# A change to a kernel

A Trainium2 kernel in raw Bass. Each change is traced through the code before it is run; then its result is given, and at the end why.

## The inputs

The reference program's inputs, by name, type and shape:

~~~text
L0_attn_x: float32 [1, 2048, 128]
L0_attn_Wq: float32 [16, 128]
L0_attn_bq: float32 [16]
L0_attn_Wk: float32 [16, 128]
L0_attn_bk: float32 [16]
L0_attn_Wv: float32 [128, 128]
L0_attn_bv: float32 [128]
L0_attn_gamma: float32 [1]
L0_ffn_gate_w: float32 [128, 64]
L0_ffn_gate_bias: float32 [64]
L0_ffn_all_gate_proj: float32 [64, 128, 96]
L0_ffn_all_up_proj: float32 [64, 128, 96]
L0_ffn_all_down_proj: float32 [64, 96, 128]
L0_ffn_sh_gate: float32 [128, 192]
L0_ffn_sh_up: float32 [128, 192]
L0_ffn_sh_down: float32 [192, 128]
L1_attn_W_off: float32 [128, 64]
L1_attn_b_off: float32 [64]
L1_attn_W_attn: float32 [128, 32]
L1_attn_b_attn: float32 [32]
L1_attn_W_out: float32 [128, 128]
L1_attn_b_out: float32 [128]
L1_ffn_gate_w: float32 [8, 128]
L1_ffn_gate_up_proj: float32 [8, 1024, 128]
L1_ffn_down_proj: float32 [8, 128, 512]
~~~

## The kernel

This version passes the check below. Parts that the changes do not touch are left out, as marked.

~~~python
import math
from contextlib import ExitStack
import concourse.bass as bass
import numpy as np
from concourse import mybir
P = 128
T = 2048
NT = T // P
BANK = 512
CH = 512
NC = T // CH
H = 8
# ... lines 13 to 16 left out
KSC = KROWS + 3
EPS = 1e-5
E0, TOP0, SCALE0 = 64, 6, 2.5
# ... lines 20 to 33 stand in the diff
        out[name] = (at, at + n)
        at += n
    return out, at
FC, NF = columns(F32_COLS)
BC, NB = columns(BF_COLS)
def constants():
# ... lines 40 to 56 left out
    ud = np.zeros((P, P))
# ... lines 58 to 70 left out
    selw, sela, selb = np.zeros((P, 2, P)), np.zeros((P, 2, P)), np.zeros((P, 4, P))
    for m in range(2):
        selw[64 + 16 * m + p // 8, m, p] = 1
        sela[32 + 16 * m + p // 8, m, p] = 1
# ... lines 75 to 87 stand in the diff
            return stack.enter_context(nc.sbuf_tensor(name, shape, dt))
        sems = {}
        def sem(name):
            if name not in sems:
                sems[name] = ctx.enter_context(nc.semaphore(name))
            return sems[name]
# ... lines 94 to 104 stand in the diff
        half = sb("half", [P, NT])
        wvt = sb("wvt", [P, P])
# ... lines 107 to 113 left out
        bol = sb("bol", [P, 2 * HP])
        wout = sb("wout", [P, P])
# ... lines 116 to 121 stand in the diff
            return CF[:, s + lo:(s + hi if hi else e)]
        def cb(name, lo=0, hi=None):
            s, e = BC[name]
            return CB[:, s + lo:(s + hi if hi else e)]
        def bank(b, n=1):
            return PS[:, b * BANK:(b + n) * BANK]
# ... lines 128 to 145 left out
        flow = ExitStack()
        PB = [sb(f"PB{i}", [P, HG, CH], f32, flow) for i in range(3)]
# ... lines 148 to 155 stand in the diff
        MK = sb("MK", [P, 2, SUB0, T], f32, moe_mem)
        SL = [sb(f"SL{i}", [P, CH], f32, moe_mem) for i in range(2)]
        SU = [sb(f"SU{i}", [P, CH], f32, moe_mem) for i in range(2)]
        HF = [sb(f"HF{i}", [P, CH], f32, moe_mem) for i in range(2)]
        top8 = sb("top8", [P, NT, 8], f32, moe_mem)
        rsum = sb("rsum", [P, NT], f32, moe_mem)
# ... lines 162 to 165 left out
        sc = sb("sc", [P, NT, E0], f32, moe_mem)
        bs = sb("bs", [P, NT, E0], f32, moe_mem)
# ... lines 168 to 173 stand in the diff
        ix = [sb(f"ix{i}", [P, NT, HP], f32, lk) for i in range(4)]
        iint = sb("iint", [P, NT, HP], mybir.dt.int32, lk)
# ... lines 176 to 181 left out
        PR = [sb(f"PR{i}", [P, T], f32, lk) for i in range(2)]
        dx = sb("dx", [P, 8], f32, lk)
# ... lines 184 to 190 stand in the diff
        N_PAIRS = len(ROUNDS) * PER_ROUND
        def pair_of(u):
# ... lines 193 to 195 left out
        def pair_banks(u):
            return bank(2 * (u % 3), 2)
        def units(slots):
# ... lines 199 to 205 stand in the diff
            m["n_body"] = len(m["body"])
            m["n_pro"] = len(m["pro"])
# ... lines 208 to 211 left out
        def _(sp):
            def load(dst, src, name="loaded"):
                sp.dma_start(dst, src).then_inc(sem(name), 16)
# ... lines 215 to 224 left out
            load(wol[:, :], a["wol"], "rest_loaded")
            load(bol[:, :], a["bol"].partition_broadcast(P), "rest_loaded")
# ... lines 227 to 244 stand in the diff
                sub, nb, npro, n = m["sub"], m["n_body"], m["n_pro"], m["halves"] // 2
                load_masks(l, 0, 0, mask_dram)
                load_masks(l, 0, 1, mask_dram)
                with sp.Fori(1, n) as it:
                    for h in range(2):
                        sp.wait_ge(sem(f"w_split{l}_{h}"), it * sub)
                        load_weights(l, it, h, weights)
                    for h in range(2):
                        sp.wait_ge(sem(f"h_ready{l}"), npro + (it - 1) * nb + (h + 1) * nb // 2)
                        load_masks(l, it, h, mask_dram)
                sp.sem_inc(sem(f"w_loaded{l}_0"), 16)
            sp.dma_start(WR[:, 2 * SUB0 - 2:2 * SUB0, :], a["wsh"]).then_inc(sem("wsh_loaded"), 16)
            load_weights(0, 0, 0, a["w0"])
            sp.wait_ge(sem("wsh_split"), 2)
            load_weights(0, 0, 1, a["w0"])
            sp.wait_ge(sem("mask_t0"), 4)
# ... lines 261 to 276 stand in the diff
        @block.tensor
        def _(pe):
            mm = nc.tensor.matmul
            ident = cf("ident")
            def transpose_norm(l):
# ... lines 282 to 288 stand in the diff
            pe.wait_ge(sem("xt_ready"), NC)
            pe.wait_ge(sem("qkv_loaded"), 64)
# ... lines 291 to 321 left out
            for tp in range(NT // 2):
                if tp >= 2:
                    pe.wait_ge(sem("bound_ready"), tp - 1)
                for tt in range(2):
                    for g in range(G):
                        for j in range(HG):
                            r = slice(32 * j, 32 * j + KROWS)
                            t = 2 * tp + tt
                            at = (4 * (tp % 2) + j) * BANK + (2 * g + tt) * P
# ... lines 331 to 339 left out
            def scores(u):
# ... lines 341 to 356 left out
            def values(u):
# ... lines 358 to 362 left out
                at = (6 + rnd % 2) * BANK
                for j in range(HG):
                    last = mm(PS[32 * j:32 * j + 32, at + q.start:at + q.stop], VS[:, n, g * HG + j, :],
                              PB[u // 2 % 3][:, 2 * (j % 2) + j // 2, q], start=(n == 0 and part == 0), stop=(n == NT - 1),
                              skip_group_check=True)
# ... lines 368 to 389 left out
            def masks_back(l, src, n):
                pe.wait_ge(sem(f"mask_ready{l}"), 1)
                for t in range(NT):
                    last = nc.tensor.transpose(PS[0:n, t * P:(t + 1) * P], src[:, t, 0:n], ident)
                last.then_inc(sem(f"mask_psum{l}"), 1)
            def moe(l):
                m = MOE[l]
                nb, npro = m["n_body"], m["n_pro"]
                gu, down_done, taken = sem(f"gu_done{l}"), sem(f"down_done{l}"), sem(f"su_done{l}")
# ... lines 399 to 409 left out
                def run(seq, base, due, it=None, first=False):
                    due = list(due)
                    for k, (slot, c) in enumerate(seq):
                        if it is not None and c == 0:
                            h, i = divmod(slot, m["sub"])
                            pe.wait_ge(sem(f"w_split{l}_{h}"), it * m["sub"] + i + 1)
                        if not (first and k < 2):
                            pe.wait_ge(taken, base + k - 1)
                        x = slice(c * CH, (c + 1) * CH)
                        for i in range(2):
                            o, w = bank(2 * (k % 2) + i), slice(i * P, (i + 1) * P)
                            mm(o, WL[:, slot, w], XH[:, x], start=True, stop=False)
                            mm(o, WH[:, slot, w], XL[:, x], start=False, stop=False)
                            last = mm(o, WH[:, slot, w], XH[:, x], start=False, stop=True)
                        last.then_inc(gu, 1)
                        due.append((slot, c))
                        if len(due) > 3:
# ... lines 427 to 441 stand in the diff
            def moe_back(l):
                for q in range(NC):
                    pe.wait_ge(sem("yt_ready"), NC * l + q + 1)
                    for t in range(4 * q, 4 * q + 4):
                        last = nc.tensor.transpose(PS[:, t * P:(t + 1) * P], YT[:, t * P:(t + 1) * P], ident)
                    last.then_inc(sem("y_psum"), 1)
# ... lines 448 to 469 left out
            for f, (kind, i) in enumerate(fills):
                base = 4 if f % 2 == 0 else 0
# ... lines 472 to 490 left out
            for t in range(NT):
                o = PS[:, 4 * BANK + t * P:4 * BANK + (t + 1) * P]
                mm(o, PR[0][:, t * P:(t + 1) * P], cw[:, :], start=True, stop=False)
                last = mm(o, PR[1][:, t * P:(t + 1) * P], cw[:, :], start=False, stop=True)
                if t % 4 == 3:
# ... lines 496 to 505 stand in the diff
            def norm_out(l):
                for q in range(NC):
                    act.wait_ge(sem("xt_psum"), NC * l + q + 1)
                    nc.scalar.copy(XT[:, q * CH:(q + 1) * CH], bank(q)).then_inc(sem("xt_ready"), 1)
            norm_out(0)
            for i in range(4):
                for step in range(2):
# ... lines 513 to 518 left out
                    nc.scalar.copy(TB[i % 3][:, :], F[i][:, :]).then_inc(sem("part_ready"), 1)
# ... lines 520 to 537 left out
            def weights_leading(slot, name):
                nc.scalar.copy(WH[:, slot, :], WR[:, slot, :]).then_inc(sem(name), 1)
# ... lines 540 to 549 left out
            def moe(l):
                m = MOE[l]
                nb, npro = m["n_body"], m["n_pro"]
                def leading(u, buf, first=False):
# ... lines 554 to 556 left out
                    nc.scalar.copy(HH[buf][:, :], HF[buf % 2][:, :]).then_inc(sem(f"hh_ready{l}"), 1)
                def run(seq, base, it=None, first=False):
                    for k in range(len(seq)):
                        act.wait_ge(sem(f"gu_done{l}"), base + k + 1)
                        if not (first and k < 2):
                            act.wait_ge(sem(f"su_done{l}"), base + k - 1)
                        A(SL[k % 2][:, :], bank(2 * (k % 2)), ACT.Silu).then_inc(sem(f"silu_done{l}"), 1)
                        if not (first and k < 1):
                            leading(base + k - 1, (k - 1) % 4, first and k < 5)
                        if it is not None:
                            for half, i, due in splits(m, k):
                                if i == 0:
                                    act.wait_ge(sem(f"w_loaded{l}_{half}"), (it + 2 - half) * 16)
# ... lines 570 to 583 stand in the diff
                for q in range(NC):
                    nc.scalar.copy(YT[:, q * CH:(q + 1) * CH], bank(4 + q)).then_inc(sem("yt_ready"), 1)
# ... lines 586 to 588 left out
            A(TS[:, :, 64:96], TS[:, :, 64:96], ACT.Exp).then_inc(sem("exps_ready"), 1)
            act.wait_ge(sem("ts_psum"), 1)
            nc.scalar.copy(TI[:, :], PS[0:64, 0:T]).then_inc(sem("ti_ready"), 1)
            nc.scalar.copy(TW[64:96, :], PS[64:96, 0:T]).then_inc(sem("ti_ready"), 1)
            for m, f in ((0, 3), (1, 8)):
                act.wait_ge(sem("expand_psum"), f)
# ... lines 595 to 607 stand in the diff
            def norm_scale(l):
                pool.wait_ge(sem("moments_ready"), l + 1)
                gp.tensor_scalar(rstd[:, :], moments[:, :, 1], EPS, None, ALU.add).then_inc(sem("var_ready"), 1)
# ... lines 611 to 616 stand in the diff
            pool.wait_ge(sem("pool_zero"), 2)
# ... lines 618 to 624 stand in the diff
                    sem(done_name), 1)
            def split_x(l):
                pool.wait_ge(sem("xt_ready"), NC * (2 * l + 2))
                gp.tensor_copy(XH[:, :], XT[:, :]).then_inc(sem("x_hi"), 1)
                pool.wait_ge(sem("x_hi"), l + 1)
                gp.tensor_tensor(XL[:, :], XT[:, :], XH[:, :].bitcast(f32), ALU.subtract).then_inc(sem("x_split"), 1)
            def split_first(l):
                for i in range(MOE[l]["sub"]):
                    weights_rest(i, f"w_hi{l}", i + 1, f"w_split{l}_0")
            def moe(l):
                m = MOE[l]
                nb, npro, sub = m["n_body"], m["n_pro"], m["sub"]
                def run(seq, base, it=None, first=False):
# ... lines 638 to 644 stand in the diff
                            pool.wait_ge(sem(f"hl_ready{l}"), base + k - 1)
# ... lines 646 to 665 stand in the diff
            split_x(0)
            split_first(0)
            moe(0)
            norm_scale(2)
# ... lines 670 to 679 stand in the diff
            TS_, TT, STT = v.tensor_scalar, v.tensor_tensor, v.scalar_tensor_tensor
            def after(ins, name, n):
                ins.then_inc(sem(name), 1)
                dve.wait_ge(sem(name), n)
            def norm(l):
# ... lines 685 to 687 left out
                for t in range(NT):
                    last = v.bn_aggr(moments[:, t, :], stats[:, t, :])
# ... lines 690 to 696 stand in the diff
            norm(0)
# ... lines 698 to 703 stand in the diff
                TS_(F[i][:, :], bank(4 * ((i + 1) % 2), 4), bqk[:, i:i + 1], 1.0 if i < 2 else 0.2 / math.sqrt(DQK),
                    ALU.add, ALU.mult).then_inc(sem("f_ready"), 1)
            dve.wait_ge(sem("v_psum"), 1)
            dve.wait_ge(sem("pool_zero"), 5)
            TT(VS[:, :, :, 0:DV], bank(4, 4).rearrange("p (t h d) -> p t h d", h=H, d=DV),
               bvb[:, :].rearrange("p (h d) -> p h d", d=DV).unsqueeze(1).to_broadcast([P, NT, H, DV]),
               ALU.add).then_inc(sem("v_ready"), 1)
            targets = [KS[0], KS[1], QS[0], QS[1]]
            def split(i):
                sel = cf("ksel") if i < 2 else cf("qsel")
                dve.wait_ge(sem("part_ready"), 2 * i + 1)
                STT(F[i][:, :], TB[i % 3][:, :], sel[:, 0:1], F[i][:, :], ALU.mult, ALU.add).then_inc(sem("rest1_ready"), 1)
# ... lines 716 to 761 left out
            dve.wait_ge(sem("xs_ready"), 1)
# ... lines 763 to 773 left out
            norm(1)
            def masks_out(l, n):
# ... lines 776 to 795 stand in the diff
            TS_(sc[:, :, :], sc[:, :, :], SCALE0, None, ALU.mult).then_inc(sem("mask_ready0"), 1)
            masks_out(0, E0)
            def moe(l):
                m = MOE[l]
                nb, npro = m["n_body"], m["n_pro"]
                def rest_of(u, buf, first=False):
# ... lines 802 to 804 left out
                    TT(HL[buf][:, :], HF[buf % 2][:, :], HH[buf][:, :].bitcast(f32), ALU.subtract).then_inc(sem(f"hl_ready{l}"), 1)
                def run(seq, base, first=False):
                    for k in range(len(seq)):
                        dve.wait_ge(sem(f"silu_done{l}"), base + k + 1)
                        if not (first and k < 2):
                            dve.wait_ge(sem(f"h_ready{l}"), base + k - 1)
# ... lines 811 to 824 stand in the diff
                    last = v.tensor_copy(X[:, 4 * q:4 * q + 4, :], bank(q).rearrange("p (t c) -> p t c", c=P))
                    last.then_inc(sem(f"x_moe{l}"), 1)
                dve.wait_ge(sem(f"x_moe{l}"), NC)
            moe(0)
            norm(2)
            dve.wait_ge(sem("xt_ready"), 2 * NC + 1)
            TS_(dx[:, :], cf("amask"), XT[:, 0:1], None, ALU.mult).then_inc(sem("dx_ready"), 1)
# ... lines 832 to 834 left out
            lg = OL[:, :, HP:2 * HP].rearrange("p t (h k) -> p t h k", k=PT)
# ... lines 836 to 871 left out
            for m in range(2):
# ... lines 873 to 879 left out
                STT(AW[:, :], bank(4 if f % 2 == 0 else 0, 4), cf("aval"), WE[:, :], ALU.is_equal, ALU.mult).then_inc(
# ... lines 881 to 884 left out
                TT(PR[m][:, :], bank(4 if f % 2 == 0 else 0, 4), AW[:, :], ALU.mult).then_inc(sem("expanded_dve"), 1)
            dve.wait_ge(sem("xs_ready"), 2)
            for q in range(NC):
                dve.wait_ge(sem("lookup_psum"), q + 1)
                last = TT(X[:, 4 * q:4 * q + 4, :], XS[:, 4 * q:4 * q + 4, :],
                          bank(4 + q).rearrange("p (t c) -> p t c", c=P), ALU.add)
            after(last, "x_lookup", 1)
# ... lines 892 to 909 stand in the diff
    d = {"x": f["L0_attn_x"].reshape(T, P), "consts": constants()}
    wqk, bqk = np.zeros((P, 4, P), np.float32), np.zeros((P, 4), np.float32)
# ... lines 912 to 923 left out
    def weights(gate, up, down, halves):
        parts = [gate.reshape(P, halves, -1, P), up.reshape(P, halves, -1, P),
                 down.reshape(halves, -1, P, P).transpose(2, 0, 1, 3)]
        return np.concatenate(parts, 3).transpose(1, 0, 2, 3)
# ... lines 928 to 932 left out
                       np.pad(f["L0_ffn_sh_down"], ((0, pad), (0, 0))), 1)[0]
    d["wol"] = np.concatenate([f["L1_attn_W_off"][:, 0::2], f["L1_attn_W_attn"]], 1)
# ... lines 935 to 943 stand in the diff
    from concourse.bass_utils import run_bass_kernel_spmd as run
    nc = bacc.Bacc("TRN2", target_bir_lowering=False, num_devices=1)
# ... lines 946 to 953 left out
~~~

## The check

Each version is built for the chip and then run in the instruction-level simulator with its race detector on. The run must end, and the outputs must be finite and agree with the reference within bounds. A version can fail by a data race, a semaphore race, a deadlock, NaN or inf, wrong values, a read of memory that it has not written, or a refusal by the build. The simulator fills memory that was never written with NaN and refuses most reads of bytes that still belong to an earlier tile.

## Change 1, to the kernel above

~~~diff
--- before.py
+++ after.py
@@ -20,14 +20,16 @@
 E1, TOP1 = 8, 2
 HP, PT = 32, 4
 SUB0 = 3
-SUB1 = 4
 HALVES0 = E0 * 96 // P // SUB0
-HALVES1 = E1
+I1 = 512
+XW = P + 1 + 2 * E1
+TILES1 = (T * TOP1 + E1 * (P - 1)) // P
+NXG = 8
 SEGMENTS0 = [(s, p0, p1, e) for s in range(SUB0) for e in range(4)
              for p0, p1 in [(max(96 * e - 128 * s, 0), min(96 * (e + 1) - 128 * s, 128))] if p0 < p1]
 F32_COLS = [("ident", P), ("ksel", 2), ("qsel", 2), ("bval", 1), ("aval", 1), ("pmask", 2), ("selx", P), ("amask", 8),
-            ("bdmask", 64), ("vx", P), ("vy", P), ("ones", P), ("selw", 2 * P)]
-BF_COLS = [("identb", P), ("ud", P), ("selb", 4 * P), ("sela", 2 * P)]
+            ("bdmask", 64), ("vx", P), ("vy", P), ("ones", P), ("selw", 2 * P), ("k16", NT), ("tri", E1 * E1), ("tileno", TILES1), ("own", TILES1), ("tok", NT + 1)]
+BF_COLS = [("identb", P), ("ud", P), ("selb", 4 * P), ("sela", 2 * P), ("before", P), ("onesb", P)]
 def columns(cols):
     at, out = 0, {}
     for name, n in cols:
@@ -75,13 +77,21 @@
     for k in range(4):
         selb[8 * k + p // 16, k, p] = 1
     c["selw"], c["sela"], c["selb"] = selw.reshape(P, -1), sela.reshape(P, -1), selb.reshape(P, -1)
+    c["k16"] = np.tile(P * np.arange(NT), (P, 1))
+    c["tri"] = np.tile(np.tril(np.ones((E1, E1))).reshape(1, -1), (P, 1))
+    c["tileno"] = np.tile(np.arange(TILES1), (P, 1))
+    c["own"] = P * np.arange(TILES1)[None, :] + p[:, None] + 1
+    c["tok"] = P * np.arange(NT + 1)[None, :] + p[:, None]
+    c["before"] = p[:, None] < p[None, :]
+    c["onesb"] = np.ones((P, P))
     return np.concatenate([np.asarray(c[n], np.float32) for n, _ in F32_COLS + BF_COLS], 1)
 def build(nc, a, out):
-    f32, bf16, f32r = mybir.dt.float32, mybir.dt.bfloat16, mybir.dt.float32r
+    f32, bf16, f32r, i32 = mybir.dt.float32, mybir.dt.bfloat16, mybir.dt.float32r, mybir.dt.int32
     ALU, ACT, AX = mybir.AluOpType, mybir.ActivationFunctionType, mybir.AxisListType
     ds = bass.ds
     mask0_dram = nc.dram_tensor("mask0_scratch", (E0, T), f32, kind="Internal").ap()
-    mask1_dram = nc.dram_tensor("mask1_scratch", (E1, T), f32, kind="Internal").ap()
+    slots_dram = nc.dram_tensor("slots_scratch", (TILES1 * P, XW), f32, kind="Internal").ap()
+    sums_dram = [nc.dram_tensor(f"sums_scratch{i}", (T + P, P), f32, kind="Internal").ap() for i in range(2)]
     ctx = ExitStack()
     with ctx:
         def sb(name, shape, dt=f32, stack=ctx):
@@ -94,11 +104,11 @@
         CF = sb("CF", [P, NF])
         CB = sb("CB", [P, NB], bf16)
         X = sb("X", [P, NT, P])
-        XN = sb("XN", [P, NT, P])
+        XN = sb("XN", [P, NT, XW])
         XS = sb("XS", [P, NT, P])
         XT = sb("XT", [P, T])
         YT = sb("YT", [P, T])
-        WR = sb("WR", [P, 2 * SUB1, 3 * P])
+        WR = sb("WR", [P, 2 * SUB0, 3 * P])
         stats = sb("stats", [P, NT, 6])
         moments = sb("moments", [P, NT, 2])
         rstd = sb("rstd", [P, NT])
@@ -116,6 +126,7 @@
         boutb = sb("boutb", [P, P])
         gw1 = sb("gw1", [P, E1])
         small = sb("small", [P, 8, NT * H])
+        padrow = sb("padrow", [P, XW])
         PS = ctx.enter_context(nc.psum_tensor("PS", [P, 8 * BANK], f32))
         def cf(name, lo=0, hi=None):
             s, e = FC[name]
@@ -148,8 +159,8 @@
         flow.close()
         att.close()
         weight_mem = ExitStack()
-        WH = sb("WH", [P, 2 * SUB1, 3 * P], f32r, weight_mem)
-        WL = sb("WL", [P, 2 * SUB1, 3 * P], f32r, weight_mem)
+        WH = sb("WH", [P, 2 * SUB0, 3 * P], f32r, weight_mem)
+        WL = sb("WL", [P, 2 * SUB0, 3 * P], f32r, weight_mem)
         moe_mem = ExitStack()
         XH = sb("XH", [P, T], f32r, moe_mem)
         XL = sb("XL", [P, T], f32r, moe_mem)
@@ -168,6 +179,36 @@
         rp = sb("rp", [P, NT, E0], f32, moe_mem)
         MT = YT
         moe_mem.close()
+        weight_mem.close()
+        late = ExitStack()
+        W1GU = sb("W1GU", [P, E1, 2 * I1], f32, late)
+        W1D = sb("W1D", [P, E1, I1 // P, P], f32, late)
+        pr1 = sb("pr1", [P, NT, E1], f32, late)
+        key1 = sb("key1", [P, NT, E1], f32, late)
+        mask1 = sb("mask1", [P, NT, E1], f32, late)
+        MB = sb("MB", [P, NT + 1, E1], bf16, late)
+        top1 = sb("top1", [P, NT, 8], f32, late)
+        rsum1 = sb("rsum1", [P, NT], f32, late)
+        passed = sb("passed", [P, E1, NT], f32, late)
+        prod = sb("prod", [P, E1, E1], f32, late)
+        ntile = sb("ntile", [P, E1], f32, late)
+        upto = sb("upto", [P, E1], f32, late)
+        base = sb("base", [P, E1], f32, late)
+        over = sb("over", [1, TILES1, E1], f32, late)
+        eidf = sb("eidf", [1, TILES1], f32, late)
+        eid = sb("eid", [1, TILES1], i32, late)
+        slot = sb("slot", [P, NT, TOP1], i32, late)
+        sparse = ExitStack()
+        XG = [sb(f"XG{i}", [P, XW], f32, sparse) for i in range(NXG)]
+        XTT = [sb(f"XTT{i}", [P, P], f32, sparse) for i in range(2)]
+        WB = [sb(f"WB{i}", [P, 2 * I1], f32, sparse) for i in range(2)]
+        SG = [sb(f"SG{i}", [P, I1], f32, sparse) for i in range(2)]
+        HT = [sb(f"HT{i}", [P, I1], f32, sparse) for i in range(2)]
+        YO = [sb(f"YO{i}", [P, P], f32, sparse) for i in range(4)]
+        hits = sb("hits", [P, 2, E1], f32, sparse)
+        wslot = sb("wslot", [P, 4], f32, sparse)
+        BS = sb("BS", [P, NT, P], f32, sparse)
+        sparse.close()
         lk = ExitStack()
         OL = sb("OL", [P, NT, 2 * HP], f32, lk)
         TS = sb("TS", [P, NT, 3 * HP], f32, lk)
@@ -184,7 +225,7 @@
         BD = sb("BD", [P, 2, P], f32, lk)
         cw = sb("cw", [P, P], f32, lk)
         lk.close()
-        weight_mem.close()
+        late.close()
         block = ctx.enter_context(nc.Block())
         ROUNDS = [(c, g) for c in range(NC) for g in range(G)]
         PER_ROUND = 2 * NT
@@ -199,7 +240,6 @@
             return [(s, c) for s in slots for c in range(NC)]
         MOE = {
             0: dict(sub=SUB0, halves=HALVES0, pro=units([SUB0 * 2 - 2, SUB0 * 2 - 1])),
-            1: dict(sub=SUB1, halves=HALVES1, pro=[]),
         }
         for m in MOE.values():
             m["body"] = units(range(2 * m["sub"]))
@@ -227,18 +267,20 @@
             load(wout[:, :], a["wout"], "rest_loaded")
             load(boutb[:, :], a["bout"].partition_broadcast(P), "rest_loaded")
             load(gw1[:, :], a["gw1"], "rest_loaded")
+            sp.wait_ge(sem("pad_ready"), 2)
+            sp.dma_start(slots_dram.rearrange("(j p) c -> p j c", p=P),
+                         padrow[:, :].unsqueeze(1).to_broadcast([P, TILES1, XW])).then_inc(sem("padded"), 16)
+            sp.dma_start(sums_dram[1].rearrange("(t p) c -> p t c", p=P),
+                         padrow[:, 0:P].unsqueeze(1).to_broadcast([P, NT + 1, P])).then_inc(sem("padded"), 16)
+            sp.dma_start(sums_dram[0][T:T + P, :], padrow[:, 0:P]).then_inc(sem("padded"), 16)
             def load_weights(l, it, h, weights):
                 sub = MOE[l]["sub"]
                 sp.dma_start(WR[:, h * sub:(h + 1) * sub, :], weights[ds(it * 2 + h, 1)].squeeze(0)).then_inc(
                     sem(f"w_loaded{l}_{h}"), 16)
             def load_masks(l, it, h, mask_dram):
                 k = it * 2 + h
-                if l == 0:
-                    for s, p0, p1, e in SEGMENTS0:
-                        sp.dma_start(MK[p0:p1, h, s, :], mask_dram[ds(k * 4 + e, 1), :].to_broadcast([p1 - p0, T])
-                                     ).then_inc(sem(f"m_loaded{l}_{h}"), 16)
-                else:
-                    sp.dma_start(MK[:, h, 0, :], mask_dram[ds(k, 1), :].to_broadcast([P, T])
+                for s, p0, p1, e in SEGMENTS0:
+                    sp.dma_start(MK[p0:p1, h, s, :], mask_dram[ds(k * 4 + e, 1), :].to_broadcast([p1 - p0, T])
                                  ).then_inc(sem(f"m_loaded{l}_{h}"), 16)
             def moe_loads(l, weights, mask_dram):
                 m = MOE[l]
@@ -261,16 +303,25 @@
             sp.dma_start(mask0_dram[:, :], MT[0:E0, :]).then_inc(sem("mask_stored0"), 16)
             sp.wait_ge(sem("mask_stored0"), 16)
             moe_loads(0, a["w0"], mask0_dram)
-            for h in range(2):
-                sp.wait_ge(sem(f"w_split0_{h}"), (HALVES0 // 2 + 1 - h) * SUB0)
-            load_weights(1, 0, 0, a["w1"])
-            load_weights(1, 0, 1, a["w1"])
-            sp.wait_ge(sem("mask_t1"), 4)
-            sp.dma_start(mask1_dram[:, :], MT[0:E1, :]).then_inc(sem("mask_stored1"), 16)
-            sp.wait_ge(sem("mask_stored1"), 16)
-            moe_loads(1, a["w1"], mask1_dram)
+            sp.wait_ge(sem("x_moe0"), NC)
+            load(W1GU[:, :, :], a["w1gu"], "w1_loaded")
+            load(W1D[:, :, :, :], a["w1d"], "w1_loaded")
+            sp.wait_ge(sem("x_lookup"), 1)
+            sp.dma_start(sums_dram[0][0:T, :].rearrange("(t p) c -> p t c", p=P), X[:, :, :]).then_inc(sem("x_kept"), 16)
+            sp.wait_ge(sem("dispatched"), 16 * NT * TOP1)
+            for j in range(TILES1):
+                if j >= NXG:
+                    sp.wait_ge(sem(f"summed{j % 2}"), 16 * ((j - NXG) // 2 + 1))
+                sp.dma_start(XG[j % NXG][:, :], slots_dram[j * P:(j + 1) * P, :]).then_inc(sem(f"xg_loaded{j % NXG}"), 16)
+            for i in range(2):
+                sp.wait_ge(sem(f"summed{i}"), 16 * ((TILES1 + 1 - i) // 2))
             for q in range(NC):
-                sp.wait_ge(sem("x_moe1"), q + 1)
+                rows = slice(q * CH, (q + 1) * CH)
+                for i, dst in ((0, X), (1, BS)):
+                    sp.dma_start(dst[:, 4 * q:4 * q + 4, :], sums_dram[i][rows, :].rearrange("(t p) c -> p t c", p=P)
+                                 ).then_inc(sem(f"sums_back{q}"), 16)
+            for q in range(NC):
+                sp.wait_ge(sem("x_final"), q + 1)
                 sp.dma_start(out[q * CH:(q + 1) * CH, :].rearrange("(t p) c -> p t c", p=P),
                              X[:, 4 * q:4 * q + 4, :]).then_inc(sem("stored"), 16)
             sp.wait_ge(sem("stored"), 16 * NC)
@@ -282,7 +333,7 @@
                 for q in range(NC):
                     pe.wait_ge(sem("xn_ready"), NC * l + q + 1)
                     for t in range(4 * q, 4 * q + 4):
-                        last = nc.tensor.transpose(PS[:, t * P:(t + 1) * P], XN[:, t, :], ident)
+                        last = nc.tensor.transpose(PS[:, t * P:(t + 1) * P], XN[:, t, 0:P], ident)
                     last.then_inc(sem("xt_psum"), 1)
             pe.wait_ge(sem("cf_loaded"), 16)
             transpose_norm(0)
@@ -427,15 +478,10 @@
                             down(*due.pop(0), base + k - 3, (k + 1) % 4)
                     return due
                 pe.wait_ge(sem("x_split"), l + 1)
-                if l == 0:
-                    pe.wait_ge(sem("wsh_split"), 2)
-                    due = run(m["pro"], 0, [], first=True)
-                    with pe.Fori(0, m["halves"] // 2) as it:
-                        run(m["body"], npro + it * nb, due, it)
-                else:
-                    due = run(m["body"], 0, [], 0, first=True)
-                    with pe.Fori(1, m["halves"] // 2) as it:
-                        run(m["body"], it * nb, due, it)
+                pe.wait_ge(sem("wsh_split"), 2)
+                due = run(m["pro"], 0, [], first=True)
+                with pe.Fori(0, m["halves"] // 2) as it:
+                    run(m["body"], npro + it * nb, due, it)
                 total = npro + nb * m["halves"] // 2
                 for k, unit in ((3, m["body"][-3]), (2, m["body"][-2]), (1, m["body"][-1])):
                     down(*unit, total - k, 4 - k)
@@ -496,10 +542,51 @@
                     last.then_inc(sem("lookup_psum"), 1)
             transpose_norm(3)
             router(1, gw1[:, :], E1)
-            masks_back(1, sc, E1)
-            pe.wait_ge(sem("mask_t1"), 4)
-            moe(1)
-            moe_back(1)
+            counts = PS[:, 5 * BANK:5 * BANK + (NT + 1) * E1]
+            pe.wait_ge(sem("chosen"), 1)
+            mm(counts, cb("before"), MB[:, :, :].rearrange("p t e -> p (t e)"), start=True, stop=False, skip_group_check=True)
+            for t in range(NT):
+                last = mm(counts[:, (t + 1) * E1:].rearrange("p (t e) -> p t e", e=E1), cb("onesb"),
+                          MB[:, t, :].unsqueeze(1).to_broadcast([P, NT - t, E1]), start=False, stop=(t == NT - 1),
+                          skip_group_check=True)
+            last.then_inc(sem("counted"), 1)
+            def slots_turned(j):
+                pe.wait_ge(sem(f"xg_loaded{j % NXG}"), 16 * (j // NXG + 1))
+                if j >= 2:
+                    pe.wait_ge(sem("turned_out"), j - 1)
+                nc.tensor.transpose(PS[:, (j % 2) * BANK:(j % 2) * BANK + P], XG[j % NXG][:, 0:P], ident).then_inc(sem("turned"), 1)
+            def gate_up(j):
+                pe.wait_ge(sem("turned_out"), j + 1)
+                pe.wait_ge(sem("w_placed"), j + 1)
+                if j >= 2:
+                    pe.wait_ge(sem("hidden_done"), j - 1)
+                for i, name in ((0, "gate_done"), (1, "up_done")):
+                    at = (2 + 2 * (j % 2) + i) * BANK
+                    for k in range(I1 // P):
+                        w = slice(i * I1 + k * P, i * I1 + (k + 1) * P)
+                        last = mm(PS[:, at + k * P:at + (k + 1) * P], WB[j % 2][:, w], XTT[j % 2][:, :], start=True, stop=True)
+                    last.then_inc(sem(name), 1)
+            def down1(j, expert):
+                pe.wait_ge(sem("hidden_done"), j + 1)
+                if j >= 2:
+                    pe.wait_ge(sem("y_taken"), j - 1)
+                o = PS[:, (6 + j % 2) * BANK:(6 + j % 2) * BANK + P]
+                for k in range(I1 // P):
+                    last = mm(o, HT[j % 2][:, k * P:(k + 1) * P], W1D[:, ds(expert, 1), k, :].squeeze(1),
+                              start=(k == 0), stop=(k == I1 // P - 1))
+                last.then_inc(sem("y_done"), 1)
+            pe.wait_ge(sem("w1_loaded"), 32)
+            pe.wait_ge(sem("experts_known"), 1)
+            slots_turned(0)
+            slots_turned(1)
+            gate_up(0)
+            for j in range(TILES1):
+                expert = pe.value_load(eid[0:1, j:j + 1], min_val=0, max_val=E1 - 1)
+                if j + 1 < TILES1:
+                    gate_up(j + 1)
+                if j + 2 < TILES1:
+                    slots_turned(j + 2)
+                down1(j, expert)
         @block.scalar
         def _(act):
             A = nc.scalar.activation
@@ -570,14 +657,9 @@
                                     if not (first and due == 0):
                                         act.wait_ge(sem(f"down_done{l}"), base + due)
                                 weights_leading(half * m["sub"] + i, f"w_hi{l}")
-                if l == 0:
-                    run(m["pro"], 0, first=True)
-                    with act.Fori(0, m["halves"] // 2) as it:
-                        run(m["body"], npro + it * nb, it)
-                else:
-                    run(m["body"], 0, 0, first=True)
-                    with act.Fori(1, m["halves"] // 2) as it:
-                        run(m["body"], it * nb, it)
+                run(m["pro"], 0, first=True)
+                with act.Fori(0, m["halves"] // 2) as it:
+                    run(m["body"], npro + it * nb, it)
                 total = npro + nb * m["halves"] // 2
                 leading(total - 1, 3)
                 act.wait_ge(sem(f"down_done{l}"), total)
@@ -595,13 +677,25 @@
                 if m == 1:
                     act.wait_ge(sem("expanded_dve"), 3)
                 nc.scalar.copy(WE[:, :], bank(4 if (f - 1) % 2 == 0 else 0, 4)).then_inc(sem("expanded_act"), 1)
-            act.wait_ge(sem("w_loaded1_0"), 16)
-            for i in range(SUB1):
-                weights_leading(i, "w_hi1")
             norm_out(3)
             act.wait_ge(sem("router1_ready"), 1)
-            A(sc[:, :, 0:E1], sc[:, :, 0:E1], ACT.Exp).then_inc(sem("scores1_ready"), 1)
-            moe(1)
+            A(pr1[:, :, :], pr1[:, :, :], ACT.Exp).then_inc(sem("scores1_ready"), 1)
+            def weights_placed(j):
+                expert = act.value_load(eid[0:1, j:j + 1], min_val=0, max_val=E1 - 1)
+                if j >= 2:
+                    act.wait_ge(sem("up_done"), j - 1)
+                nc.scalar.copy(WB[j % 2][:, :], W1GU[:, ds(expert, 1), :].squeeze(1)).then_inc(sem("w_placed"), 1)
+            act.wait_ge(sem("w1_loaded"), 32)
+            act.wait_ge(sem("experts_known"), 1)
+            weights_placed(0)
+            weights_placed(1)
+            for j in range(TILES1):
+                act.wait_ge(sem("gate_done"), j + 1)
+                if j >= 2:
+                    act.wait_ge(sem("hidden_done"), j - 1)
+                A(SG[j % 2][:, :], bank(2 + 2 * (j % 2)), ACT.Silu).then_inc(sem("gate_silu"), 1)
+                if j + 2 < TILES1:
+                    weights_placed(j + 2)
         @block.gpsimd
         def _(pool):
             gp = nc.gpsimd
@@ -611,6 +705,7 @@
                 pool.wait_ge(sem("var_ready"), l + 1)
                 gp.tensor_tensor(rstd[:, :], rstd[:, :], half[:, :], ALU.pow).then_inc(sem("rstd_ready"), 1)
             gp.memset(half[:, :], -0.5).then_inc(sem("pool_zero"), 1)
+            gp.memset(padrow[:, :], 0.0).then_inc(sem("pad_ready"), 1)
             gp.memset(VS[:, :, :, 16:32], 0.0).then_inc(sem("pool_zero"), 1)
             gp.memset(hxy[:, :, :, :], 0.0).then_inc(sem("pool_zero"), 1)
             gp.memset(MR[:, :, :, :], 0.0).then_inc(sem("pool_zero"), 1)
@@ -618,7 +713,7 @@
             gp.memset(VS[:, :, :, 16:17], 1.0).then_inc(sem("pool_zero"), 1)
             norm_scale(0)
             pool.wait_ge(sem("xn_ready"), NC)
-            gp.tensor_tensor(XS[:, :, :], X[:, :, :], XN[:, :, :], ALU.add).then_inc(sem("xs_ready"), 1)
+            gp.tensor_tensor(XS[:, :, :], X[:, :, :], XN[:, :, 0:P], ALU.add).then_inc(sem("xs_ready"), 1)
             def weights_rest(slot, hi_name, hi_value, done_name):
                 pool.wait_ge(sem(hi_name), hi_value)
                 gp.tensor_tensor(WL[:, slot, :], WR[:, slot, :], WH[:, slot, :].bitcast(f32), ALU.subtract).then_inc(
@@ -638,7 +733,7 @@
                     for k, (slot, c) in enumerate(seq):
                         h, s = divmod(slot, sub)
                         if it is not None and c == 0 and s == 0:
-                            per = len(SEGMENTS0) if l == 0 else 1
+                            per = len(SEGMENTS0)
                             pool.wait_ge(sem(f"m_loaded{l}_{h}"), (it + 1) * 16 * per)
                         pool.wait_ge(sem(f"su_done{l}"), base + k + 1)
                         if not (first and k < 2):
@@ -646,20 +741,15 @@
                         if it is None:
                             ins = gp.tensor_copy(HF[k % 2][:, :], SU[k % 2][:, :])
                         else:
-                            mask = MK[:, h, s if l == 0 else 0, c * CH:(c + 1) * CH]
+                            mask = MK[:, h, s, c * CH:(c + 1) * CH]
                             ins = gp.tensor_tensor(HF[k % 2][:, :], SU[k % 2][:, :], mask, ALU.mult)
                         ins.then_inc(sem(f"h_ready{l}"), 1)
                         if it is not None:
                             for half, i, due in splits(m, k - 1):
                                 weights_rest(half * sub + i, f"w_hi{l}", (it * 2 + 2 - half) * sub + i + 1, f"w_split{l}_{half}")
-                if l == 0:
-                    run(m["pro"], 0, first=True)
-                    with pool.Fori(0, m["halves"] // 2) as it:
-                        run(m["body"], npro + it * nb, it)
-                else:
-                    run(m["body"], 0, 0, first=True)
-                    with pool.Fori(1, m["halves"] // 2) as it:
-                        run(m["body"], it * nb, it)
+                run(m["pro"], 0, first=True)
+                with pool.Fori(0, m["halves"] // 2) as it:
+                    run(m["body"], npro + it * nb, it)
             norm_scale(1)
             for i in range(2):
                 weights_rest(2 * SUB0 - 2 + i, "wsh_hi", i + 1, "wsh_split")
@@ -670,10 +760,21 @@
             pool.wait_ge(sem("x_moe0"), NC)
             gp.tensor_tensor(XS[:, :, :], X[:, :, :], boutb[:, :].unsqueeze(1).to_broadcast([P, NT, P]),
                              ALU.add).then_inc(sem("xs_ready"), 1)
-            split_first(1)
             norm_scale(3)
-            split_x(1)
-            moe(1)
+            pool.wait_ge(sem("padded"), 48)
+            pool.wait_ge(sem("x_kept"), 16)
+            pool.wait_ge(sem("rows_ready"), 3)
+            for t in range(NT):
+                for k in range(TOP1):
+                    gp.indirect_dma_start(slots_dram[:, :], bass.IndirectOffsetOnAxis(ap=slot[:, t, k:k + 1], axis=0),
+                                          XN[:, t, :], None).then_inc(sem("dispatched"), 16)
+            for j in range(TILES1):
+                pool.wait_ge(sem("y_taken"), j + 1)
+                if j >= 2:
+                    pool.wait_ge(sem(f"summed{j % 2}"), 16 * (j // 2))
+                gp.indirect_dma_start(sums_dram[j % 2][:, :],
+                                      bass.IndirectOffsetOnAxis(ap=XG[j % NXG][:, P:P + 1].bitcast(i32), axis=0),
+                                      YO[j % 4][:, :], None, compute_op=ALU.add).then_inc(sem(f"summed{j % 2}"), 16)
         @block.vector
         def _(dve):
             v = nc.vector
@@ -690,7 +791,7 @@
                 after(last, "moments_ready", l + 1)
                 dve.wait_ge(sem("rstd_ready"), l + 1)
                 for t in range(NT):
-                    last = TS_(XN[:, t, :], X[:, t, :], moments[:, t, 0:1], rstd[:, t:t + 1], ALU.subtract, ALU.mult)
+                    last = TS_(XN[:, t, 0:P], X[:, t, :], moments[:, t, 0:1], rstd[:, t:t + 1], ALU.subtract, ALU.mult)
                     if t % 4 == 3:
                         last.then_inc(sem("xn_ready"), 1)
             dve.wait_ge(sem("x_loaded"), 16)
@@ -698,6 +799,9 @@
             dve.wait_ge(sem("cb_loaded"), 16)
             dve.wait_ge(sem("cf_loaded"), 16)
             v.tensor_copy(CB[:, :], YT[:, 0:NB]).then_inc(sem("cb_ready"), 1)
+            v.tensor_copy(XN[:, :, P:P + 1].bitcast(i32), cf("tok", 0, NT).unsqueeze(2)).then_inc(sem("rows_ready"), 1)
+            dve.wait_ge(sem("pad_ready"), 1)
+            v.tensor_copy(padrow[:, P:P + 1].bitcast(i32), cf("tok", NT, NT + 1)).then_inc(sem("pad_ready"), 1)
             dve.wait_ge(sem("qkv_loaded"), 64)
             for i in range(4):
                 dve.wait_ge(sem("proj_done"), i + 1)
@@ -776,20 +880,22 @@
                 dve.wait_ge(sem(f"mask_psum{l}"), 1)
                 for q in range(NC):
                     v.tensor_copy(MT[0:n, q * CH:(q + 1) * CH], PS[0:n, q * BANK:(q + 1) * BANK]).then_inc(sem(f"mask_t{l}"), 1)
-            def choose(l, n, k, scores, key):
+            def choose(l, n, k, scores, key, top, left, total, flags=None):
                 for t in range(NT):
-                    last = v.max(top8[:, t, :], key[:, t, 0:n])
+                    last = v.max(top[:, t, :], key[:, t, 0:n])
                 after(last, f"top_step{l}", 1)
-                after(v.memset(top8[:, :, k:8], -3e38), f"top_step{l}", 2)
+                after(v.memset(top[:, :, k:8], -3e38), f"top_step{l}", 2)
                 for t in range(NT):
-                    last = v.match_replace(rp[:, t, 0:n], top8[:, t, :], key[:, t, 0:n], -1e30)
+                    last = v.match_replace(left[:, t, 0:n], top[:, t, :], key[:, t, 0:n], -1e30)
                 after(last, f"top_step{l}", 3)
-                after(TT(rp[:, :, 0:n], rp[:, :, 0:n], key[:, :, 0:n], ALU.not_equal), f"top_step{l}", 4)
-                after(TT(scores[:, :, 0:n], scores[:, :, 0:n], rp[:, :, 0:n], ALU.mult), f"top_step{l}", 5)
-                after(v.reduce_sum(rsum[:, :], scores[:, :, 0:n], AX.X), f"top_step{l}", 6)
+                after(TT(left[:, :, 0:n], left[:, :, 0:n], key[:, :, 0:n], ALU.not_equal), f"top_step{l}", 4)
+                if flags is not None:
+                    v.tensor_copy(flags, left[:, :, 0:n]).then_inc(sem("chosen"), 1)
+                after(TT(scores[:, :, 0:n], scores[:, :, 0:n], left[:, :, 0:n], ALU.mult), f"top_step{l}", 5)
+                after(v.reduce_sum(total[:, :], scores[:, :, 0:n], AX.X), f"top_step{l}", 6)
             dve.wait_ge(sem("scores0_ready"), 1)
             after(TT(bs[:, :, :], sc[:, :, :], gb0[:, :].unsqueeze(1).to_broadcast([P, NT, E0]), ALU.add), "keys_ready", 1)
-            choose(0, E0, TOP0, sc, bs)
+            choose(0, E0, TOP0, sc, bs, top8, rp, rsum)
             after(TS_(rsum[:, :], rsum[:, :], 1e-20, None, ALU.add), "top_step0", 7)
             after(v.reciprocal(rsum[:, :], rsum[:, :]), "top_step0", 8)
             after(TT(sc[:, :, :], sc[:, :, :], rsum[:, :].unsqueeze(2).to_broadcast([P, NT, E0]), ALU.mult), "top_step0", 9)
@@ -811,14 +917,9 @@
                         TT(SU[k % 2][:, :], bank(2 * (k % 2) + 1), SL[k % 2][:, :], ALU.mult).then_inc(sem(f"su_done{l}"), 1)
                         if not (first and k < 1):
                             rest_of(base + k - 1, (k - 1) % 4, first and k < 5)
-                if l == 0:
-                    run(m["pro"], 0, first=True)
-                    with dve.Fori(0, m["halves"] // 2) as it:
-                        run(m["body"], npro + it * nb)
-                else:
-                    run(m["body"], 0, first=True)
-                    with dve.Fori(1, m["halves"] // 2) as it:
-                        run(m["body"], it * nb)
+                run(m["pro"], 0, first=True)
+                with dve.Fori(0, m["halves"] // 2) as it:
+                    run(m["body"], npro + it * nb)
                 rest_of(npro + nb * m["halves"] // 2 - 1, 3)
                 for q in range(NC):
                     dve.wait_ge(sem("y_psum"), NC * l + q + 1)
@@ -892,18 +993,74 @@
             norm(3)
             dve.wait_ge(sem("router_psum1"), 1)
             lg = PS[:, 4 * BANK:4 * BANK + NT * E1].rearrange("p (t e) -> p t e", e=E1)
-            after(v.reduce_max(rsum[:, :], lg, AX.X), "r1_step", 1)
-            TT(sc[:, :, 0:E1], lg, rsum[:, :].unsqueeze(2).to_broadcast([P, NT, E1]), ALU.subtract).then_inc(sem("router1_ready"), 1)
+            v.memset(MB[:, NT, :], 0.0)
+            after(v.reduce_max(rsum1[:, :], lg, AX.X), "r1_step", 1)
+            TT(pr1[:, :, :], lg, rsum1[:, :].unsqueeze(2).to_broadcast([P, NT, E1]), ALU.subtract).then_inc(sem("router1_ready"), 1)
             dve.wait_ge(sem("scores1_ready"), 1)
-            after(v.reduce_sum(rsum[:, :], sc[:, :, 0:E1], AX.X), "r1_step", 2)
-            after(v.reciprocal(rsum[:, :], rsum[:, :]), "r1_step", 3)
-            after(TT(sc[:, :, 0:E1], sc[:, :, 0:E1], rsum[:, :].unsqueeze(2).to_broadcast([P, NT, E1]), ALU.mult), "r1_step", 4)
-            after(v.tensor_copy(bs[:, :, 0:E1], sc[:, :, 0:E1]), "r1_step", 5)
-            choose(1, E1, TOP1, sc, bs)
-            after(v.reciprocal(rsum[:, :], rsum[:, :]), "r1_step", 6)
-            TT(sc[:, :, 0:E1], sc[:, :, 0:E1], rsum[:, :].unsqueeze(2).to_broadcast([P, NT, E1]), ALU.mult).then_inc(sem("mask_ready1"), 1)
-            masks_out(1, E1)
-            moe(1)
+            after(v.reduce_sum(rsum1[:, :], pr1[:, :, :], AX.X), "r1_step", 2)
+            after(v.reciprocal(rsum1[:, :], rsum1[:, :]), "r1_step", 3)
+            after(TT(pr1[:, :, :], pr1[:, :, :], rsum1[:, :].unsqueeze(2).to_broadcast([P, NT, E1]), ALU.mult), "r1_step", 4)
+            after(v.tensor_copy(key1[:, :, :], pr1[:, :, :]), "r1_step", 5)
+            choose(1, E1, TOP1, pr1, key1, top1, mask1, rsum1, MB[:, 0:NT, :])
+            after(v.reciprocal(rsum1[:, :], rsum1[:, :]), "r1_step", 6)
+            TT(XN[:, :, P + 1 + E1:XW], pr1[:, :, :], rsum1[:, :].unsqueeze(2).to_broadcast([P, NT, E1]), ALU.mult).then_inc(
+                sem("rows_ready"), 1)
+            dve.wait_ge(sem("counted"), 1)
+            counts = PS[:, 5 * BANK:5 * BANK + (NT + 1) * E1].rearrange("p (t e) -> p t e", e=E1)
+            after(TT(passed[:, :, :], counts[:, NT, :].unsqueeze(2).to_broadcast([P, E1, NT]),
+                     cf("k16").unsqueeze(1).to_broadcast([P, E1, NT]), ALU.is_gt), "slot_step", 1)
+            after(v.reduce_sum(ntile[:, :], passed[:, :, :], AX.X), "slot_step", 2)
+            after(TT(prod[:, :, :], ntile[:, :].unsqueeze(1).to_broadcast([P, E1, E1]),
+                     cf("tri").rearrange("p (a b) -> p a b", b=E1), ALU.mult), "slot_step", 3)
+            after(v.reduce_sum(upto[:, :], prod[:, :, :], AX.X), "slot_step", 4)
+            TT(over[:, :, :], upto[0:1, :].unsqueeze(1).to_broadcast([1, TILES1, E1]),
+               cf("tileno")[0:1, :].unsqueeze(2).to_broadcast([1, TILES1, E1]), ALU.is_le)
+            after(TT(base[:, :], upto[:, :], ntile[:, :], ALU.subtract), "slot_step", 5)
+            v.reduce_sum(eidf[:, :], over[:, :, :], AX.X)
+            after(TS_(base[:, :], base[:, :], float(P), 1.0, ALU.mult, ALU.add), "slot_step", 6)
+            TS_(eid[:, :], eidf[:, :], E1 - 1.0, None, ALU.min).then_inc(sem("experts_known"), 1)
+            after(TT(key1[:, :, :], counts[:, 0:NT, :], base[:, :].unsqueeze(1).to_broadcast([P, NT, E1]), ALU.add),
+                  "slot_step", 7)
+            after(TT(XN[:, :, P + 1:P + 1 + E1], key1[:, :, :], mask1[:, :, :], ALU.mult), "slot_step", 8)
+            for t in range(NT):
+                last = v.max(top1[:, t, :], XN[:, t, P + 1:P + 1 + E1])
+            after(last, "slot_step", 9)
+            TS_(slot[:, :, :], top1[:, :, 0:TOP1], -1.0, None, ALU.add).then_inc(sem("rows_ready"), 1)
+            def turned_out(j):
+                dve.wait_ge(sem("turned"), j + 1)
+                if j >= 2:
+                    dve.wait_ge(sem("up_done"), j - 1)
+                v.tensor_copy(XTT[j % 2][:, :], PS[:, (j % 2) * BANK:(j % 2) * BANK + P]).then_inc(sem("turned_out"), 1)
+            def y_out(j):
+                dve.wait_ge(sem("y_done"), j + 1)
+                if j >= 4:
+                    dve.wait_ge(sem(f"summed{j % 2}"), 16 * ((j - 4) // 2 + 1))
+                TS_(YO[j % 4][:, :], PS[:, (6 + j % 2) * BANK:(6 + j % 2) * BANK + P], wslot[:, j % 4:j % 4 + 1], None,
+                    ALU.mult).then_inc(sem("y_taken"), 1)
+            turned_out(0)
+            turned_out(1)
+            for j in range(TILES1):
+                g = XG[j % NXG]
+                STT(hits[:, j % 2, :], g[:, P + 1:P + 1 + E1], cf("own", j, j + 1), g[:, P + 1 + E1:XW], ALU.is_equal,
+                    ALU.mult).then_inc(sem("slot_hits"), 1)
+                dve.wait_ge(sem("gate_silu"), j + 1)
+                dve.wait_ge(sem("up_done"), j + 1)
+                if j >= 2:
+                    dve.wait_ge(sem("y_done"), j - 1)
+                TT(HT[j % 2][:, :], bank(3 + 2 * (j % 2)), SG[j % 2][:, :], ALU.mult).then_inc(sem("hidden_done"), 1)
+                dve.wait_ge(sem("slot_hits"), j + 1)
+                v.reduce_sum(wslot[:, j % 4:j % 4 + 1], hits[:, j % 2, :], AX.X).then_inc(sem("slot_weight"), 1)
+                if j + 2 < TILES1:
+                    turned_out(j + 2)
+                if j >= 1:
+                    dve.wait_ge(sem("slot_weight"), j)
+                    y_out(j - 1)
+            dve.wait_ge(sem("slot_weight"), TILES1)
+            y_out(TILES1 - 1)
+            for q in range(NC):
+                dve.wait_ge(sem(f"sums_back{q}"), 32)
+                TT(X[:, 4 * q:4 * q + 4, :], X[:, 4 * q:4 * q + 4, :], BS[:, 4 * q:4 * q + 4, :], ALU.add).then_inc(
+                    sem("x_final"), 1)
 _OUT_SHAPE = (1, T, P)
 def _layout(i):
     f = {k: np.asarray(v) for k, v in i.items()}
@@ -935,9 +1092,8 @@
     d["bol"] = np.concatenate([f["L1_attn_b_off"][0::2], f["L1_attn_b_attn"]])
     d["wout"], d["bout"] = f["L1_attn_W_out"], f["L1_attn_b_out"]
     d["gw1"] = f["L1_ffn_gate_w"].T
-    gu = f["L1_ffn_gate_up_proj"].reshape(E1, 2, -1, P)
-    d["w1"] = weights(gu[:, 0].transpose(2, 0, 1).reshape(P, -1), gu[:, 1].transpose(2, 0, 1).reshape(P, -1),
-                      f["L1_ffn_down_proj"].transpose(0, 2, 1).reshape(-1, P), HALVES1)
+    d["w1gu"] = f["L1_ffn_gate_up_proj"].transpose(2, 0, 1)
+    d["w1d"] = f["L1_ffn_down_proj"].reshape(E1, P, I1 // P, P).transpose(3, 0, 2, 1)
     return {k: np.ascontiguousarray(v, np.float32) for k, v in d.items()}
 def kernel(**inputs):
     import concourse.bacc as bacc
~~~

### Trace

1. Inventory, in the diff's order.
   - Constants: SUB1 and HALVES1 go. I1=512, XW=128+1+16=145, NXG=8, TILES1=(4096+1016)//128=39. New CF columns k16, tri, tileno, own, tok; new CB columns before, onesb.
   - DRAM: slots [4992,145] and sums0/sums1 [2176,128] replace mask1.
   - SBUF: XN widens to 145 columns, WR/WH/WL shrink to 6 slots, padrow is added. weight_mem now closes before `late`; inside `late`, `sparse` and `lk` share bytes.
   - SP: padding, W1 loads, x_kept, XG loads, sums_back, final stores.
   - PE: counts in bank 5, tile transposes in 0/1, gate/up in 2..5, down in 6/7.
   - ACT: WB copies and Silu. Pool: 32 scatters, 39 accumulating scatters. DVE: tok columns, routing arithmetic, per-tile work, final add. Host: w1gu and w1d layouts.

2. Is 39 tiles enough? The sum of ceil(n_e/128) with sum n_e=4096 is at most (4096+8·127)/128=39.9, hence 39. `own` and `tileno` have 39 columns. NB is 1152-256+128+256=1280 (128+128+512+256+128+128), and YT[:,0:NB] has 2048 columns.

3. Padding. Pool memsets padrow (pad_ready 1). DVE waits 1 and writes column 128 as int32 2048+p (pad_ready 2). SP waits 2. Only Pool can meet the DVE wait. Could SP block before the loads DVE needs? DVE first needs x_loaded, cb_loaded and cf_loaded; the issues of those are in left-out lines above the printed bottom of the load list, so they precede the wait as far as the print shows. Three DMAs increment `padded`, and the only wait is the total, 48. Sums1 has 17·128 rows and receives NT+1=17 blocks.

4. Counts. MB[:,NT,:] is memset without an increment, then flags are written with `chosen`. DVE is strict FIFO, and the memset is followed by several waited operations, so `chosen` covers it. The first matmul covers 17·8=136 columns with start=True and sets their bits; t=0 adds to 16 blocks, t=15 adds to block 16 only. Block t becomes earlier partitions plus earlier token tiles; block 16 is the total. bf16 flags of 0/1 are exact. Bank 5 was last read by DVE in the lookup add, before `chosen`.

5. Slot arithmetic. `passed` compares the total with 0,128,...,1920, whose sum is the ceiling. `tri` sums b≤a, giving upto. base=(upto-ntile)·128+1. key1·mask1 gives slot+1 for two experts and 0 elsewhere; max over 8 values puts both first, minus 1 gives the row. Each TT has at most one PSUM input. `over` is written without its own wait: is eidf reading it stale? The following base TT is waited by slot_step 5, and it finishes after `over` in the FIFO; eidf is likewise covered by slot_step 6. eid ≤ 7 by the min.

6. Dispatch. Pool waits padded 48, x_kept 16, rows_ready 3. The three increments are tok, weights, slot, all on DVE in order, and 3 needs all. XN columns 0:128 come from norm(3), 128 from tok, 129:137 from step 8, 137:145 from the weights, so no unwritten byte is sent. Destination rows are unique, as the DMA page of the Trainium skill demands for scatters. SP waits 512=16·32, the total.

7. Accumulates. Within a tile the tokens belong to one expert, hence are distinct; pad rows carry 2048+p, distinct by partition. Two accumulates on one buffer would lose updates. j=2 waits summed0≥16, j=3 waits summed1≥16, j=38 waits summed0≥304=16·19, the nineteen earlier even tiles. They are serialised, and the two parities use different DRAM tensors. Final waits: (40)//2=20 and 39//2=19, matching the even and odd tiles.

8. XG ring. j=8 waits summed0≥16, tile 0. That scatter followed y_taken 1, which DVE issues after `hits` for tile 0, and tile 0's transpose came earlier. j=38 waits 16·((30)//2+1)=256, the sixteenth even tile, j=30. The ring holds. xg_loaded gets one load per use, the next one gated as above.

9. PE/ACT/DVE rings. Transposing tile j into bank j%2 waits turned_out j-1, tile j-2 copied. XTT and WB rewriting wait up_done j-1. Gate/up banks wait hidden_done j-1, which implies Silu read the gate. HT waits y_done j-1. Down bank waits y_taken j-1. YO j=4 waits summed0 16. SG waits hidden_done j-1. Gate_up(1) writes banks 4/5 after turned_out 2, which follows DVE's last read of counts; no collision. Readers of one tile sit in different banks: ACT in 2, DVE in 3.

10. Can the loop stall? Trip 0: PE gate_up(1) needs turned_out 2 and w_placed 2, both in the prologues; transpose(2) needs turned_out 1; down(0) needs hidden_done 1, for which DVE needs gate_silu 1 and up_done 1, already issued. DVE then takes turned_out(2): turned 3 is issued before down(0). Trip j has the same shape: y_out(j-1) needs y_done j, issued one trip before. Trip 38 skips both guards, and y_out(38) closes DVE. Nothing circular is found.

11. Weight of a slot: hits compares slot+1 with own=128j+p+1; one match, times its probability. Pad rows hold 0 and give weight 0. The reduce waits slot_hits, and y_out waits slot_weight j for tile j-1.

12. Memory reuse. W1GU covers old WH/WL/XH bytes. SP used to wait w_split0; now it waits x_moe0≥4. Pool's WL writes in the last body trip precede later h_ready increments in program order on each core, and down_done → yt → y_psum → x_moe0 follow the last h_ready. The exact k of the last split is in a left-out `splits`; a WL write after the last h_ready would be open, but PE needs half 0 split before the next trip's k=0 and Pool calls it only for k-1, so an earlier k is likely. `sparse` over `lk`: XG loads follow dispatch, WB follows experts_known, both after the lookup.

13. Space. `late` is about 54 KB against the former 24.5 KB under `lk`; the full `lk` total is left out and cannot be formed.

14. Mathematics. WB chunk as lhsT and XTT as rhs give hidden×token; HT as lhsT and W1D give token×channel. Host: w1gu is transposed to (P,E,1024), w1d to (128,E,4,P), matching. Four start=True chunks in one bank never accumulate, so cleared bits do no harm. Old `moe` copied its result over X, with the residual source in left-out lines; the new path adds onto X from x_kept, the natural residual, but this cannot be confirmed.

15. value_load on PE and ACT follows experts_known, with min and max within 8 experts; indirect and accumulating DMAs are issued from Pool, as the Trainium skill's DMA page requires.

16. Weighing: no certain fault is found. The riskiest access is the repeated read-modify-write of sums_dram, closed by `pool.wait_ge(sem(f"summed{j % 2}"), 16 * (j // 2))`. What remains open is the WL/W1GU overlap, the `lk` space and the residual. The forecast is a pass.

Verdict before the run: it passes the check (chance of passing: 77 in 100).

### Result

The version passed the check. It also gave the right result on a Trainium2 chip.

## Why change 1 passed

A near version failed with a data race:

~~~text
PsumBankConflict: PSUM bank conflict (core 0): DVE READ(PS) and the earlier PE WRITE(PS) both use PSUM bank 0, partitions 0-31, and nothing orders them: the earlier instruction is PE instruction #4385 and engine DVE is only synchronized with PE instructions through #4384.
Prior Instruction I-4170 :  PE Matmult wait:S[xg_loaded1]>=16 out=[dt.float32@PS_set+128:[[4096, 128], [1, 128]]] in=[dt.float32@CF_set:[[1151, 128], [1, 128]], dt.float32@XG1_set:[[145, 128], [1, 128]]] start_tensor_calc=True stop_tensor_calc=True is_transpose=True tile_size=(128, 128) tile_position=(0, 0)  update:S[turned]++1
[cut]
~~~

From that version to this one:

~~~diff
--- before.py
+++ after.py
@@ -555,5 +555,5 @@
                 if j >= 2:
                     pe.wait_ge(sem("turned_out"), j - 1)
-                nc.tensor.transpose(PS[:, (j % 2) * P:(j % 2 + 1) * P], XG[j % NXG][:, 0:P], ident).then_inc(sem("turned"), 1)
+                nc.tensor.transpose(PS[:, (j % 2) * BANK:(j % 2) * BANK + P], XG[j % NXG][:, 0:P], ident).then_inc(sem("turned"), 1)
             def gate_up(j):
                 pe.wait_ge(sem("turned_out"), j + 1)
@@ -571,5 +571,5 @@
                 if j >= 2:
                     pe.wait_ge(sem("y_taken"), j - 1)
-                o = PS[:, BANK + (j % 2) * P:BANK + (j % 2 + 1) * P]
+                o = PS[:, (6 + j % 2) * BANK:(6 + j % 2) * BANK + P]
                 for k in range(I1 // P):
                     last = mm(o, HT[j % 2][:, k * P:(k + 1) * P], W1D[:, ds(expert, 1), k, :].squeeze(1),
@@ -1031,10 +1031,10 @@
                 if j >= 2:
                     dve.wait_ge(sem("up_done"), j - 1)
-                v.tensor_copy(XTT[j % 2][:, :], PS[:, (j % 2) * P:(j % 2 + 1) * P]).then_inc(sem("turned_out"), 1)
+                v.tensor_copy(XTT[j % 2][:, :], PS[:, (j % 2) * BANK:(j % 2) * BANK + P]).then_inc(sem("turned_out"), 1)
             def y_out(j):
                 dve.wait_ge(sem("y_done"), j + 1)
                 if j >= 4:
                     dve.wait_ge(sem(f"summed{j % 2}"), 16 * ((j - 4) // 2 + 1))
-                TS_(YO[j % 4][:, :], PS[:, BANK + (j % 2) * P:BANK + (j % 2 + 1) * P], wslot[:, j % 4:j % 4 + 1], None,
+                TS_(YO[j % 4][:, :], PS[:, (6 + j % 2) * BANK:(6 + j % 2) * BANK + P], wslot[:, j % 4:j % 4 + 1], None,
                     ALU.mult).then_inc(sem("y_taken"), 1)
             turned_out(0)
~~~

The easiest break is PSUM bank sharing in the new two-deep pipeline. PE may transpose tile 1 while DVE still copies tile 0. `slots_turned(j)` waits on `turned_out` only from `j >= 2`, so nothing separates tiles 0 and 1. In this version `PS[:, (j % 2) * BANK:(j % 2) * BANK + P]` puts them in banks 0 and 1. The wait for `j - 1` then covers every earlier tile in the same bank.

The near version used `(j % 2) * P`, so both parities lay in bank 0. Its message names I-4170, a transpose that waits on `xg_loaded1` and writes `PS_set+128`. That is tile 1, against a DVE read of bank 0, likely `turned_out(0)`. Different columns do not help. The rule is the PSUM page's: two engines must be kept apart by bank and quadrant, and the message enforces the same.

The down outputs in that version shared bank 1 in the same way. They now use `(6 + j % 2) * BANK`, since bank 1 holds odd transposes. Each is reused only after `y_taken` for tile j-2. No printed message shows a down conflict; this part was not run separately. The chip result agrees with the pass.

The trace in hindsight. The forecast was right. Step 9 decided it: it places tile j in bank j%2 and ties reuse to `turned_out`, `hidden_done` and `y_taken`. It does not say that the transpose of tile 1, unordered against the copy of tile 0, is safe only because its bank differs.

Step 10 is false in "y_out(38) closes DVE": four `x_final` adds follow, each waiting `sums_back{q}` at 32, met by two loads of 16. The trace never followed these; they add no cycle.

Step 12 guessed the last split's position from the left-out `splits`. Step 13 left the `lk` total unformed, step 14 left the residual open, and step 3 relied on unseen loads. The pass settles space and the residual on the tested inputs, and shows no WL/W1GU race in the simulator. Step 16 ranked the DRAM accumulates above the bank split.

To carry over. When a change adds a two-deep PSUM pipeline whose waits cover only tile j-2, check that neighbouring tiles' outputs lie in different banks, because disjoint columns of one bank do not separate a PE write from a DVE read.
